# A change to a kernel

A Trainium2 kernel in raw Bass. Each change is traced through the code before it is run; then its result is given, and at the end why.

## The inputs

From the reference program:

~~~python
kernel_name = 'mk_adaln_ffn_d2_seqx_r8_31f2a5'
~~~

The reference program's inputs, by name, type and shape:

~~~text
x: float32 [4, 256, 256]
fside_BxSxS_0: float32 [4, 256, 256]
cond_512: float32 [4, 64]
L0_cond_w: float32 [256]
L0_cond_u: float32 [256]
L0_ffn_ln_w: float32 [256]
L0_ffn_ff_ln_w: float32 [256]
L0_ffn_wq: float32 [256, 2048]
L0_ffn_wk: float32 [256, 512]
L0_ffn_wv: float32 [256, 512]
L0_ffn_wo: float32 [2048, 256]
L0_ffn_gate_w: float32 [256, 8]
L0_ffn_w1: float32 [8, 256, 896]
L0_ffn_w3: float32 [8, 256, 896]
L0_ffn_w2: float32 [8, 896, 256]
L1_cond_w: float32 [256]
L1_cond_u: float32 [256]
L1_ffn_w_gate: float32 [704, 256]
L1_ffn_w_up: float32 [704, 256]
L1_ffn_w_down: float32 [256, 704]
L1_ffn_up_reorder_index: int32 [256]
L1_ffn_down_reorder_index: int32 [704]
~~~

## The kernel

This version passes the check below. Parts that the changes do not touch are left out, as marked.

~~~python
import numpy as np
import concourse.bass as bass
from concourse import mybir
from contextlib import ExitStack
F32 = mybir.dt.float32
F16 = mybir.dt.float16
BF16 = mybir.dt.bfloat16
I32 = mybir.dt.int32
U32 = mybir.dt.uint32
ALU = mybir.AluOpType
ACT = mybir.ActivationFunctionType
AX = mybir.AxisListType
P = 128
B, S, D = 4, 256, 256
TT = S // P
NT = B * TT
C = D // P
H, KVH, HD = 16, 4, 128
NE, FF = 8, 896
FC = FF // P
FA, FB = 4 * P, FF - 4 * P
MT = 2 * B * S // P + NE - 1
SLOTS = MT * P
WEXP = C * FF * 2 + FC * D
RING = 3
INTER = 704
IQ = 88
NI = INTER // IQ
IH = INTER // 2
WS = 64.0
EPS = 1e-5
QKV = (H + 2 * KVH) * HD
# ... lines 33 to 39 stand in the diff
FP8_MAX = 448.0
MAGIC = 1.5 * 2.0 ** 20
FP8_LEAST = 2.0 ** -6
def constants():
    pos = np.arange(S, dtype=np.float32)
# ... lines 45 to 50 left out
    before = (np.arange(P)[:, None] < np.arange(P)[None, :]).astype(np.float32)
    iota = np.tile(np.arange(NE, dtype=np.float32), (P, 1))
    tiles = np.tile(np.arange(MT, dtype=np.float32), (P, 1))
# ... lines 54 to 57 left out
def build(nc, t, out):
    ctx = ExitStack()
    with ctx:
        def sb(name, shape, dt=F32):
            return ctx.enter_context(nc.sbuf_tensor(name, shape, dt))
        def sem(name):
            return ctx.enter_context(nc.semaphore(name))
# ... lines 65 to 71 left out
        before = con[:, P + BLK:2 * P + BLK]
# ... lines 73 to 92 left out
        areg = sb("areg", [P, 4096 + 4096 + 2048 + 8192])
# ... lines 94 to 106 left out
        cond_buf = (recurrence_buffers(10240), recurrence_buffers(6912))
        x_in = sb("x_in", [P, B, TT * D])
# ... lines 109 to 115 left out
        ysb = cut(areg, 3712, 2 * D).rearrange("p (k n) -> p k n", k=2)
# ... lines 117 to 122 left out
        qtT = cut(areg, 5216, NI * P // 2, BF16).rearrange("p (c n) -> p c n", c=NI)
# ... lines 124 to 128 left out
        x0 = sb("x0", [P, NT, D])
        ratio1 = sb("ratio1", [P, NT, D])
        fT = ratio1[:, :, :].rearrange("p (b i) n -> p b (i n)", b=B)
        x1 = x0
        wln = sb("wln", [P, C])
        ffln = sb("ffln", [P, D])
        wu = sb("wu", [P, 4, C])
        cond = sb("cond", [P, B, 64])
        tf = sb("tf", [P, 6, B])
# ... lines 138 to 145 stand in the diff
        ssq = sb("ssq", [P, 3, NT])
        srow = cut(areg, 14240, 2 * INTER + D)
        q1w = cut(areg, 15904, C * INTER, BF16).rearrange("p (m c n) -> p m c n", m=2, c=C)
        q1d = cut(areg, 17312, NI * D // 2, BF16).rearrange("p (c n) -> p c n", c=NI)
        hot_place = cut(breg, 2048, NT * P, F16).rearrange("p (k n) -> p k n", n=P)
        hot_tile = cut(breg, 4096, NT * MT, F16).rearrange("p (k n) -> p k n", n=MT)
# ... lines 152 to 154 left out
        wmax = sb("wmax", [P, NI])
        winv = sb("winv", [P, NI])
        wscale = sb("wscale", [P, 3, NI])
        didx = sb("didx", [IQ, NI], I32)
# ... lines 159 to 162 left out
        pw = ctx.enter_context(nc.psum_tensor("pw", [P, 512], F32))
        rt = sb("rt", [P, 14, NT * NE])
# ... lines 165 to 171 left out
        exi = sb("exi", [P, 2, NE], I32)
        slotf = sb("slotf", [P, 2, NT])
        sloti = sb("sloti", [P, 2, NT], I32)
        cmp = sb("cmp", [P, MT * NE])
        tmap = sb("tmap", [P, 1, MT])
        tmi = sb("tmi", [1, MT], I32)
        endi = sb("endi", [1, NE], I32)
        identb = sb("identb", [P, P], BF16)
        rs = sb("rs", [P, 10, NT])
        place = sb("place", [P, 2, 2 * NT], I32)
        placef = sb("placef", [P, 2, 2 * NT])
        row_ids = sb("row_ids", [P, MT], I32)
        h2_dram = nc.dram_tensor("h2_dram", (NT * P, D), F32).ap()
        scale_dram = nc.dram_tensor("scale_dram", (2 * INTER + D,), F32).ap()
# ... lines 186 to 192 stand in the diff
            "score_done max_done nmax_done exp_done recip_done norm_done norm2_done pT_done pThi_done pTlo_done "
            "av_done ohi_done olo_done wo_done x1a_done "
            "ssq2_ready rstd2_ready h2_ready h2T_done h2T_copied gate_tile d_ready ge_ready mk_ready rank_done tmap_ready "
            "hot_ready ids_done ids_ready identb_ready "
            "rq_ready rqT_done rq_copied ratio1_copied wscale_ready xsum_ready "
# ... lines 198 to 202 left out
        s_f = [sem(f"f_in{b}") for b in range(B)]
        s_x = [sem(f"x_in{b}") for b in range(B)]
        s_w = [sem(f"w_in{k}") for k in range(RING)]
        s_xs = [sem(f"xs_in{k}") for k in range(4)]
        s_y = [sem(f"y_out{k}") for k in range(2)]
# ... lines 208 to 212 left out
        def load_expert(eng, e):
# ... lines 214 to 227 left out
        def _(sp):
# ... lines 229 to 243 left out
            for b in range(B):
                sp.dma_start(x_in[:, b].rearrange("p (i d) -> p i d", i=TT), tokens(t["x"], b)).then_inc(s_x[b], 16)
# ... lines 246 to 261 left out
            for e in range(NE):
                if e >= RING:
                    last = sp.value_load(endi[0:1, e - RING:e - RING + 1], min_val=1, max_val=MT + 1)
# ... lines 265 to 267 left out
                sp.sem_inc(s["w_ready"], 1)
# ... lines 269 to 273 left out
        def wo_bank(n):
            return pw[:, 0:D] if n % 2 else po[:, 0:D] if n < 4 else pt2[:, 0, 0:D]
        def attention_steps(eng, step, middle, beside=None):
            for u in range(LAG):
                step(u, u % 2)
                if beside and u < 4:
                    beside(u)
            with eng.Fori(0, H // 2) as i:
                step(i * 2 + LAG, LAG % 2)
                step(i * 2 + LAG + 1, 1 - LAG % 2)
            middle()
            with eng.Fori(0, (H - LAG) // 2) as i:
                step(i * 2 + H + LAG, LAG % 2)
# ... lines 287 to 310 stand in the diff
        def _(pe):
            pe.wait_ge(s["ident_in"], 16)
            for b in range(B):
                pe.wait_ge(s_f[b], 16)
                if b >= 2:
                    pe.wait_ge(s["fT_copied"], b - 1)
                for c in range(C):
                    for i in range(TT):
                        last = nc.tensor.transpose(pb[b % 2][:, c * S + i * P:c * S + (i + 1) * P],
                                                   f_tok[:, b, i, c * P:(c + 1) * P], ident)
                last.then_inc(s["fT_done"], 1)
            def ratio_transposes(n):
                pe.wait_ge(s["ratT_ready"], n + 1)
                if n >= 2:
                    pe.wait_ge(s["x0_ready"], n - 1)
                for i in range(TT):
                    for c in range(C):
                        last = nc.tensor.transpose(sc2[:, n % 2, i * D + c * P:i * D + (c + 1) * P],
                                                   cond_buf[0][4][:, c * S + i * P:c * S + (i + 1) * P], ident)
# ... lines 330 to 342 left out
            def split_products(bank, w, m, first=True, final=True):
                order = ((0, 0), (0, 1), (1, 0))
# ... lines 345 to 354 left out
            pe.wait_ge(s["hlo_done"], B)
            pe.wait_ge(s["hi_done"], B)
            pe.wait_ge(s["qkvhi_done"], 1)
            pe.wait_ge(s["qkvlo_done"], 1)
            pe.wait_ge(s["fT_copied"], B)
# ... lines 360 to 432 left out
            def step(u, parity):
                if within(u, 0):
                    pe.wait_ge(s["swap_done"], KU + u - 1)
                    proj(None, pb[parity], (u % H) * HD, u // H)
                if within(u, 2):
                    scores(u - 2, parity)
                if within(u, 4):
                    prob_transposes(u - 4, parity)
                if within(u, 5):
                    weighted_values(u - 5, 1 - parity)
            pe.wait_ge(s["vlo_done"], NT)
            pe.wait_ge(s["x0_ready"], B)
# ... lines 445 to 456 left out
            def ratio_piece(b, i, bank):
                pe.wait_ge(s["ratT_ready"], B + b + 1)
# ... lines 459 to 463 left out
            def weight_piece(m, kc, half, bank):
# ... lines 465 to 469 left out
                if (kc, half) == (1, 1):
                    last.then_inc(s["rqT_done"], 1)
            def down_piece(hc, half, bank):
# ... lines 473 to 477 left out
            def x_transposes(n, k, piece=None):
                pe.wait_ge(s_xs[k], 16 * (n // 4 + 1))
                if not isinstance(n, int) or n >= 1:
                    pe.wait_ge(s["xT_copied"], n)
                if piece:
                    piece(po)
                for c in range(C):
                    last = nc.tensor.transpose(po[:, c * P:(c + 1) * P], xs[k][:, c * P:(c + 1) * P], ident)
                last.then_inc(s["xT_done"], 1)
            def up(n, parity, base, part):
                lo, w = (0, FA) if part == 0 else (FA, FB)
                for m in range(2):
                    bank = (pb[m] if part == 0 else sc2[:, m])[:, 0:w]
                    for c in range(C):
                        last = nc.tensor.matmul(bank, xsT[:, parity, c * P:(c + 1) * P],
                                                wreg[:, bass.ds(base + (m * C + c) * FF + lo, w)], start=c == 0, stop=c == C - 1)
                last.then_inc(s["upa_done" if part == 0 else "upb_done"], 1)
            def h_transposes(n):
                pe.wait_ge(s["inner_b_done"], n + 1)
                if not isinstance(n, int) or n >= 1:
# ... lines 498 to 501 left out
            def down(n, parity, piece=None):
                pe.wait_ge(s["hTlo_done"], n + 1)
                pe.wait_ge(s["w2lo_done"], n + 1)
                if not isinstance(n, int) or n >= 1:
                    pe.wait_ge(s["y_copied"], n)
                if piece:
                    piece(pw)
                for c in range(FC):
                    last = split_products(pw[:, 0:D], lambda a: hhT[:, a, c, :], lambda a: w2s[parity][a][:, c, :], c == 0, c == FC - 1)
                last.then_inc(s["down_done"], 1)
            pe.wait_ge(s["tmap_ready"], 1)
            pe.wait_ge(s["identb_ready"], 1)
            pe.sem_inc(s["down_done"], 1)
            x_transposes(0, 0)
# ... lines 516 to 540 stand in the diff
                    pe.wait_ge(s["qxT_copied"], i)
                else:
                    pe.wait_ge(s["xT_copied"], MT)
                for c in range(C):
                    last = nc.tensor.transpose(po[:, :].bitcast(BF16)[:, c * P:(c + 1) * P], qx[:, i // 2 % 2, i % 2, c * P:(c + 1) * P], identb[:, :])
                last.then_inc(s["qxT_done"], 1)
            def gate_up(i):
# ... lines 548 to 551 left out
                else:
                    pe.wait_ge(s["inner_b_done"], MT)
# ... lines 554 to 560 left out
            def inner_transposes(i):
# ... lines 562 to 564 left out
                else:
                    pe.wait_ge(s["hTlo_done"], MT)
# ... lines 567 to 569 left out
            def down_quantised(i):
# ... lines 571 to 573 left out
                else:
                    pe.wait_ge(s["y_copied"], MT)
# ... lines 576 to 587 left out
        def _(act):
            links = [0]
            def link(ins):
                links[0] += 1
                ins.then_inc(s["act_link"], 1)
                act.wait_ge(s["act_link"], links[0])
# ... lines 594 to 598 left out
            def exponential_of_keys(n, parity, bufs):
                E = bufs[0][:, parity]
                first = bufs is cond_buf[0]
                act.wait_ge(s["kmin_ready" if first else "ku_ready"], n + 1)
# ... lines 603 to 607 left out
            def exponentials_of_batch(n, parity, bufs):
                exponential_of_keys(n, parity, bufs)
                exponential_of_sums(n, parity, bufs)
# ... lines 611 to 614 left out
            nc.scalar.activation(tf[:, 1, :], tf[:, 0, :], ACT.Exp, scale=-1.0).then_inc(s["tf_exp"], 1)
            link(nc.scalar.activation(dec[:, 0, :, :], wu[:, 0:4:2, :], ACT.Exp))
            nc.scalar.activation(dec[:, 1, :, :], dec[:, 0, :, :], ACT.Exp, scale=-1.0).then_inc(s["dec_exp"], 1)
# ... lines 618 to 621 left out
            for b in range(B):
                act.wait_ge(s_x[b], 16)
                nc.scalar.activation(sg[:, b, :], x_in[:, b, :], ACT.Sigmoid).then_inc(s["sg_exp"], 1)
            def split_high():
# ... lines 626 to 630 left out
                nc.scalar.activation(qkv16[:, 0, :, 20 * HD:], stage[:, :, 20 * HD:], ACT.Copy, scale=WS).then_inc(s["qkvhi_done"], 1)
# ... lines 632 to 684 left out
            def o_high(u):
                act.wait_ge(s["av_done"], u + 1)
                nc.scalar.copy(oT[:, 0, bass.ds(u % H, 1), :].rearrange("p a n -> p (a n)"), po[:, :]).then_inc(s["ohi_done"], 1)
            for n in range(KU):
                swap_halves(n, n % 2)
                act.wait_ge(s["v_done"], n + 1)
                nc.scalar.copy(v16[:, 0, n, :], (po, pw)[n % 2][:, :]).then_inc(s["vhi_done"], 1)
            def step(u, parity):
                if within(u, 3):
                    exponentials(u - 3, 1 - parity)
                if within(u, 4):
                    pT_high(u - 4, parity)
                if within(u, 0):
                    swap_halves(KU + u, parity)
                if within(u, 5):
                    o_high(u - 5)
            def wo_high(u):
                hs = slice(u * 4, u * 4 + 4)
                act.wait_ge(s["wo_in"], 16)
                nc.scalar.activation(wo16[:, 0, hs], stage_wo[:, hs], ACT.Copy, scale=WS).then_inc(s["wohi_done"], 1)
            attention_steps(act, step, lambda: act.wait_ge(s["wo_done"], NT // 2), wo_high)
            act.wait_ge(s["av_done"], QU)
            act.wait_ge(s["olo_done"], QU)
            def squares_of_tile(i):
                act.wait_ge(s["x1a_done"], i + 1)
                nc.scalar.activation(h2[:, i, :], x0[:, i, :], ACT.Square, accum_out=ssq[:, 0, i:i + 1]).then_inc(s["ssq2_ready"], 1)
# ... lines 711 to 722 left out
            def ratio_piece(b, i, bank):
# ... lines 724 to 726 left out
            def weight_piece(m, kc, half, bank):
# ... lines 728 to 732 left out
            def down_piece(hc, half, bank):
                last = nc.scalar.copy(q1d[0:IQ, half * (NI // 2):(half + 1) * (NI // 2), hc * P:(hc + 1) * P],
                                      bank[0:IQ, D:].bitcast(BF16).rearrange("p (c n) -> p c n", c=NI // 2))
                if (hc, half) == (1, 1):
                    last.then_inc(s["rq_copied"], 1)
            def copy_xT(n, parity, piece=None):
                act.wait_ge(s["xT_done"], n + 1)
                if piece:
                    piece(po)
                if not isinstance(n, int) or n >= 2:
                    act.wait_ge(s["upb_done"], n - 1)
                nc.scalar.copy(xsT[:, parity, :], po[:, 0:D]).then_inc(s["xT_copied"], 1)
            act.wait_ge(s["tmap_ready"], 1)
            act.wait_ge(s["h2_out"], 16 * NT)
            copy_xT(0, 0)
            def w2_high(n, parity):
                e = act.value_load(tmi[0:1, bass.ds(n, 1)], min_val=0, max_val=NE - 1)
                act.wait_ge(s["w_ready"], e + 1)
                if not isinstance(n, int) or n >= 2:
                    act.wait_ge(s["down_done"], n)
                nc.scalar.activation(w2s[parity][0].rearrange("p c n -> p (c n)"),
# ... lines 754 to 790 stand in the diff
                    act.wait_ge(s["qx_ready"], p)
                nc.scalar.activation(xsig, x1[:, 2 * p:2 * p + 2, :].rearrange("p i n -> p (i n)"), ACT.Sigmoid)\
                    .then_inc(s["sgx_ready"], 1)
            def copy_qxT(i):
# ... lines 795 to 798 left out
            def gate_of_tile(i):
                act.wait_ge(s["gate_ready"], i + 1)
                nc.scalar.activation(gsig, gate, ACT.Sigmoid, scale=rs[:, 3, i:i + 1]).then_inc(s["gsig_ready"], 1)
# ... lines 802 to 810 left out
            for i in range(NT):
# ... lines 812 to 814 left out
                nc.scalar.activation(tscaled, tval, ACT.Copy, scale=rs[:, 8, i:i + 1]).then_inc(s["scaled_ready"], 1)
# ... lines 816 to 822 left out
                nc.scalar.copy(qtT[0:IQ, :, :], pt2[0:IQ, 0, :].bitcast(BF16).rearrange("p (c n) -> p c n", c=NI)).then_inc(s["qtT_copied"], 1)
        @block.vector
        def _(dve):
            links = [0]
            V = nc.vector
            def link(ins):
                links[0] += 1
                ins.then_inc(s["dve_link"], 1)
                dve.wait_ge(s["dve_link"], links[0])
            def clamp_keys(b):
# ... lines 833 to 835 left out
                V.tensor_scalar(cond_buf[0][0][:, b % 2, 1, :], fT[:, b, :], 30.0, None, ALU.min).then_inc(s["kmin_ready"], 1)
            clamp_keys(0)
            dve.wait_ge(s["par_in"], 16 * 5)
            shifted_keys(V, cond_buf[0][1][:, 0], 0, 0)
            V.tensor_reduce(out=tf[:, 0, :], in_=cond[:, :, :], axis=AX.X, op=ALU.add).then_inc(s["tfsum"], 1)
            dve.wait_ge(s["tf_exp"], 1)
            link(V.tensor_scalar(tf[:, 2, :], tf[:, 1, :], 1.0, None, ALU.add))
            link(V.reciprocal(tf[:, 3, :], tf[:, 2, :]))
            V.tensor_scalar(tf[:, 4, :], tf[:, 3, :], 0.5, 0.5, ALU.mult, ALU.add)
            link(V.tensor_scalar(tf[:, 5, :], tf[:, 3, :], 0.2, 0.8, ALU.mult, ALU.add))
            dve.wait_ge(s["dec_exp"], 1)
            for l in range(2):
                for c in range(C):
# ... lines 849 to 857 stand in the diff
                    for k in range(2):
                        src = E[:, k, c * S:(c + 1) * S]
                        V.tensor_tensor_scan(out=fwd[:, k, c * S:(c + 1) * S], data0=a, data1=src, initial=0.0,
                                             op0=ALU.mult, op1=ALU.add)
                        last = V.tensor_tensor_scan(out=bwd[:, k, c * S:(c + 1) * S][:, ::-1], data0=a, data1=src[:, ::-1],
                                                    initial=0.0, op0=ALU.mult, op1=ALU.add)
                return last
            def mixing_ratio(b):
                E2, U2, fwd, bwd, rat = cond_buf[0]
                dve.wait_ge(s["e_ready"], b + 1)
                link(scans(E2[:, b % 2], fwd, bwd, lambda c: decay[:, 0, c, b:b + 1]))
                link(V.tensor_tensor(fwd[:, :, :], fwd[:, :, :], bwd[:, :, :], ALU.add))
                dve.wait_ge(s["u_ready"], b + 1)
                V.tensor_tensor(fwd[:, :, :], fwd[:, :, :], U2[:, b % 2], ALU.add).then_inc(s["u_used"], 1)
                dve.wait_ge(s["u_used"], b + 1)
                link(V.tensor_scalar(fwd[:, 1, :], fwd[:, 1, :], 1e-8, None, ALU.max))
                link(V.reciprocal(bwd[:, 1, :], fwd[:, 1, :]))
                if b >= 1:
                    dve.wait_ge(s["rat_done"], b)
                V.scalar_tensor_tensor(rat, fwd[:, 0, :], tf[:, 5, b:b + 1], bwd[:, 1, :], ALU.mult, ALU.mult)\
                    .then_inc(s["ratT_ready"], 1)
# ... lines 879 to 924 left out
            def times_sin(n):
                dve.wait_ge(s["swap_done"], n + 1)
                V.tensor_tensor(batches_of(t2[:, n % 2, :]), batches_of(t2[:, n % 2, :]),
                                rope_sin.rearrange("p (a n) -> p a n", a=1).to_broadcast([P, 2, S]), ALU.mult).then_inc(s["sin_done"], 1)
            def v_low(i):
                dve.wait_ge(s["vhi_done"], i + 1)
                V.tensor_tensor(v16[:, 1, i, :], (po, pw)[i % 2][:, :], v16[:, 0, i, :], ALU.subtract).then_inc(s["vlo_done"], 1)
# ... lines 932 to 941 left out
            def normalise(u, parity):
                dve.wait_ge(s["exp_done"], u + 1)
                V.reciprocal(sums[:, parity, 1, :], sums[:, parity, 0, :]).then_inc(s["recip_done"], 1)
# ... lines 945 to 950 left out
            def row_max(u, parity):
# ... lines 952 to 954 left out
                dve.sem_inc(s["dve_paused"], 1)
                for b in range(2):
                    for qb in range(2):
                        o, w = (0, P) if qb == 0 else (P, 2 * P)
                        k = 2 * b + qb
                        last = V.tensor_tensor_reduce(out=pr[:, parity, b, o:o + w], in0=sc2[:, b, o:o + w], in1=mask[:, o:o + w],
                                                      scale=1.0, scalar=-3e38, op0=ALU.add, op1=ALU.max,
# ... lines 962 to 968 left out
            def o_low(u):
                dve.wait_ge(s["ohi_done"], u + 1)
                V.tensor_tensor(oT[:, 1, bass.ds(u % H, 1), :].rearrange("p a n -> p (a n)"), po[:, :],
                                oT[:, 0, bass.ds(u % H, 1), :].rearrange("p a n -> p (a n)"), ALU.subtract).then_inc(s["olo_done"], 1)
            def step(u, parity):
                if within(u, 0):
                    rope(KU + u, parity)
                if within(u, 3):
                    normalise(u - 3, 1 - parity)
                if within(u, 2):
                    row_max(u - 2, parity)
                if within(u, 4):
                    pT_low(u - 4, parity)
                if within(u, 5):
                    o_low(u - 5)
            def residual(n):
                dve.wait_ge(s["wo_done"], n + 1)
                V.scalar_tensor_tensor(x0[:, n, :], wo_bank(n), 1.0 / (WS * WS), x0[:, n, :],
                                       ALU.mult, ALU.add).then_inc(s["x1a_done"], 1)
# ... lines 988 to 1019 left out
            V.tensor_tensor(MK, M1, M2, ALU.add).then_inc(s["mk_ready"], 1)
# ... lines 1021 to 1043 left out
            link(V.tensor_scalar(place[:, 1, :], slots, P - 1, None, ALU.bitwise_and))
            link(V.tensor_copy(placef[:, :, :], place[:, :, :]))
            def over(x, n):
                return x.rearrange("p (k a) -> p k a", a=1).to_broadcast([P, x.shape[1], n])
            link(V.tensor_tensor(hot_tile, iota_t.rearrange("p (a n) -> p a n", a=1).to_broadcast([P, 2 * NT, MT]),
                                 over(placef[:, 0, :], MT), ALU.is_equal))
            for k in range(2):
                V.tensor_tensor(hot_tile[:, k * NT:(k + 1) * NT], hot_tile[:, k * NT:(k + 1) * NT], over(token_id, MT), ALU.mult)
            for k in range(2):
                V.tensor_tensor(hot_place[:, k * NT:(k + 1) * NT], iota_p.rearrange("p (a n) -> p a n", a=1).to_broadcast([P, NT, P]),
                                over(placef[:, 1, k * NT:(k + 1) * NT], P), ALU.is_equal).then_inc(s["hot_ready"], 1)
            cmpv = cmp[:, :].rearrange("p (t e) -> p t e", e=NE)
            link(V.tensor_tensor(cmpv, ex8[:, 2:3, :].to_broadcast([P, MT, NE]),
                                 iota_t.rearrange("p (t a) -> p t a", a=1).to_broadcast([P, MT, NE]), ALU.is_le))
            link(V.tensor_reduce(out=tmap[:, 0, :], in_=cmpv, axis=AX.X, op=ALU.add))
            link(V.tensor_scalar(tmi[0:1, :], tmap[0:1, 0, :], float(NE - 1), None, ALU.min))
            dve.wait_ge(s["ids_done"], 1)
            V.tensor_copy(row_ids[:, :], pw[:, 0:MT]).then_inc(s["ids_ready"], 1)
            V.tensor_scalar(endi[0:1, :], ex8[0:1, 2, :], 1.0, None, ALU.add).then_inc(s["tmap_ready"], 1)
            V.tensor_copy(identb[:, :], ident).then_inc(s["identb_ready"], 1)
            def round_e4m3(link, dst, v, g):
                link(V.tensor_scalar(g.bitcast(I32), v.bitcast(I32), 0x7F800000, None, ALU.bitwise_and))
# ... lines 1066 to 1103 stand in the diff
                    link(V.tensor_scalar(g, g, FP8_LEAST, MAGIC, ALU.max, ALU.mult))
# ... lines 1105 to 1114 stand in the diff
                done = s["inner_a_done" if part == 0 else "inner_b_done"]
                dve.wait_ge(s["silu_a_done" if part == 0 else "silu_b_done"], n + 1)
                if part == 0 and (not isinstance(n, int) or n >= 1):
                    dve.wait_ge(s["hT_done"], n)
                V.tensor_tensor(hh[:, lo:hi], silu_out[:, lo:hi], b, ALU.mult).then_inc(done, 1)
            def w2_low(n, parity):
                e = dve.value_load(tmi[0:1, bass.ds(n, 1)], min_val=0, max_val=NE - 1)
                dve.wait_ge(s["w2hi_done"], n + 1)
                V.scalar_tensor_tensor(w2s[parity][1].rearrange("p c n -> p (c n)"),
                                       wreg[:, bass.ds((e % RING) * WEXP + 2 * C * FF, FC * D)], WS,
                                       w2s[parity][0].rearrange("p c n -> p (c n)"), ALU.mult, ALU.subtract).then_inc(s["w2lo_done"], 1)
            def hT_low(n):
                dve.wait_ge(s["hT_copied"], n + 1)
# ... lines 1128 to 1163 stand in the diff
            dve.wait_ge(s["scale_in"], 16)
            def combine(p):
                dve.wait_ge(s_g[p % 2], 64 * (p // 2 + 1))
                for k in range(2):
                    for i in (2 * p, 2 * p + 1):
                        last = V.scalar_tensor_tensor(x1[:, i, :], y12[:, k, i, :], gts[:, i, 3 + k:4 + k], x1[:, i, :], ALU.mult, ALU.add)
# ... lines 1170 to 1172 left out
            def scale_of_rows(at, value, i, n, done=None):
                r = [rs[:, at + k, i:i + n] for k in range(4)]
                link(V.tensor_reduce(out=r[0], in_=value, axis=AX.X, op=ALU.max, apply_absolute_value=True))
                link(V.reciprocal(r[3], r[0]))
                V.tensor_scalar(r[1], r[0], 1.0 / FP8_MAX, None, ALU.mult)
                last = V.tensor_scalar(r[2], r[3], FP8_MAX, None, ALU.mult)
# ... lines 1179 to 1236 left out
        def _(pool):
            G = nc.gpsimd
            links = [0]
            def link(ins):
                links[0] += 1
                ins.then_inc(s["pool_link"], 1)
                pool.wait_ge(s["pool_link"], links[0])
            link(G.memset(nhalf[:, :], -0.5))
            def rstd(first, count, done):
                link(G.tensor_scalar(ssq[:, 1, first:first + count], ssq[:, 0, first:first + count], 1.0 / D, EPS, ALU.mult, ALU.add))
                G.tensor_tensor(ssq[:, 2, first:first + count], ssq[:, 1, first:first + count], nhalf[:, 0:count], ALU.pow).then_inc(done, 1)
            def recurrence_inputs(l, b):
                n = l * B + b
                E, U = cond_buf[l][0][:, b % 2], cond_buf[l][1][:, b % 2]
                if l == 0:
                    pool.wait_ge(s["fT_copied"], b + 1)
                if n >= 2:
                    pool.wait_ge(s["u_used"], n - 1)
                if l == 0:
                    pool.wait_ge(s["ek_ready"], b + 1)
                    G.tensor_tensor(E[:, 0, :], E[:, 1, :], fT[:, b, :], ALU.mult).then_inc(s["e_ready"], 1)
                else:
                    G.tensor_scalar(E[:, 1, :], fT[:, b, :], 30.0, None, ALU.min)
                if n >= 1:
                    if n == 1:
                        pool.wait_ge(s["ku_ready"], 1)
                    shifted_keys(G, U, l, b)
                pool.wait_ge(s["uexp_ready"], n + 1)
                if l == 1:
                    G.tensor_tensor(E[:, 0, :], E[:, 1, :], fT[:, b, :], ALU.mult)
                link(G.tensor_tensor(U[:, 0, :], U[:, 1, :], fT[:, b, :], ALU.mult))
                G.tensor_tensor(U, U, E, ALU.subtract).then_inc(s["u_ready"], 1)
# ... lines 1269 to 1274 left out
            def rotated(n, parity, dst):
                pool.wait_ge(s["sin_done"], n + 1)
                G.tensor_tensor(dst, t1[:, parity, :], t2[:, parity, :], ALU.add).then_inc(s["radd_done"], 1)
            def rope_sum(n, parity):
                pool.wait_ge(s["swap_done"], n + 1)
                G.tensor_tensor(t2[:, parity, :].rearrange("p (b n) -> p b n", b=2), t2[:, parity, :].rearrange("p (b n) -> p b n", b=2),
                                rope_sin.rearrange("p (a n) -> p a n", a=1).to_broadcast([P, 2, S]), ALU.mult).then_inc(s["sin_done"], 1)
# ... lines 1282 to 1294 left out
            def step(u, parity):
                if within(u, 3):
                    normalise_second(u - 3, 1 - parity)
                if within(u, 0):
                    rope_sum(KU + u, parity)
# ... lines 1300 to 1302 left out
            def gather_rows(name):
                for c in range(NI):
                    G.indirect_dma_start(out=rows[0:IQ, c * D:(c + 1) * D], out_offset=None, in_=t[name],
                                         in_offset=bass.IndirectOffsetOnAxis(ap=didx[:, c:c + 1], axis=0)).then_inc(s["rows_in"], 16)
# ... lines 1307 to 1312 left out
            def gather_tiles(*tiles):
                for n in tiles:
                    if n >= 4:
                        pool.wait_ge(s["xT_done"], n - 3)
                    G.indirect_dma_start(out=xs[n % 4], out_offset=None, in_=h2_dram[:, :],
                                         in_offset=bass.IndirectOffsetOnAxis(ap=row_ids[:, n:n + 1], axis=0)).then_inc(s_xs[n % 4], 16)
            def send_scales(m):
                q, k, at = (IQ, NI, m * INTER) if m < 2 else (P, C, 2 * INTER)
                pool.wait_ge(s["wscale_ready"], m + 1)
                with nc.allow_non_contiguous_dma(reason="a scale of each partition"):
                    G.dma_start(scale_dram[at:at + q * k].rearrange("(k p) -> p k", p=q), wscale[0:q, m, 0:k]).then_inc(s["scale_out"], 16)
# ... lines 1324 to 1347 stand in the diff
            pool.wait_ge(s["u_used"], 2 * B)
            pool.wait_ge(s_y[0], 16 * ((MT + 1) // 2 + 1))
            pool.wait_ge(s_y[1], 16 * (MT // 2 + 1))
            def gather_pair(p):
                for i in (2 * p, 2 * p + 1):
                    for k in range(2):
                        G.indirect_dma_start(out=y12[:, k, i, :], out_offset=None, in_=ys_dram[:, :],
                                             in_offset=bass.IndirectOffsetOnAxis(ap=sloti[:, k, i:i + 1], axis=0)).then_inc(s_g[p % 2], 16)
            def add_input(i):
                pool.wait_ge(s["yo_read"], i + 1)
                G.tensor_tensor(yo[:, i % 2, :], yo[:, i % 2, :], x1[:, i, :], ALU.add).then_inc(s["yo_ready"], 1)
            def gate_times(i):
                pool.wait_ge(s["gsig_ready"], i + 1)
                G.tensor_tensor(gprods[i % 2], gate, gsig, ALU.mult)
                pool.wait_ge(s["up_ready"], i + 1)
                G.tensor_tensor(upvs[i % 2], upvs[i % 2], srow[:, INTER:2 * INTER], ALU.mult).then_inc(s["p_ready"], 1)
# ... lines 1364 to 1391 left out
~~~

## The check

Each version is built for the chip and then run in the instruction-level simulator with its race detector on. The run must end, and the outputs must be finite and agree with the reference within bounds. A version can fail by a data race, a semaphore race, a deadlock, NaN or inf, wrong values, a read of memory that it has not written, or a refusal by the build. The simulator fills memory that was never written with NaN and refuses most reads of bytes that still belong to an earlier tile.

## Change 1, to the kernel above

~~~diff
--- before.py
+++ after.py
@@ -33,7 +33,6 @@
 PAIR = 2 * S
 KU = 2 * KVH
 QU = 2 * H
-ROUND = 8
 LAG = 5
 SCALE = float(HD) ** -0.5
 BLK = 3 * P
@@ -138,8 +137,6 @@
         dec = sb("dec", [P, 2, 2, C])
         decay = sb("decay", [P, 2, C, B])
         gate_w = sb("gate_w", [P, C, NE])
-        cond1 = sb("cond1", [P, B, C + 1])
-        cond1b = sb("cond1b", [P, 2, C + 1])
         mx = sb("mx", [P, 2, 2, 4])
         sums = sb("sums", [P, 2, 2, 4])
         nhalf = sb("nhalf", [P, 4])
@@ -186,7 +183,7 @@
         ys_dram = nc.dram_tensor("ys_dram", (SLOTS, D), F32).ap()
         names = (
             "ident_in con_in par_in norm_in qkv_in wo_in didx_in rows_in h2_out scale_out scale_in "
-            "act_link dve_link pool_link side_link dve_paused "
+            "act_link dve_link pool_link dve_paused "
             "fT_done fT_copied kmin_ready ek_ready e_ready tfsum tf_exp dec_exp sg_exp ku_ready uexp_ready u_ready u_used "
             "ratT_ready rat_done x0_ready ssq_ready rstd_ready xn_ready hTp_done hi_done hlo_done "
             "qkvhi_done qkvlo_done wohi_done wolo_done proj_done rope_done swap_done sin_done radd_done v_done vhi_done vlo_done "
@@ -287,24 +284,16 @@
                 step(i * 2 + H + LAG + 1, 1 - LAG % 2)
             for u in range(H + LAG + (H - LAG) // 2 * 2, QU + LAG):
                 step(u, u % 2)
-        def expert_steps(eng, step, ratio_piece, weight_piece, down_piece):
-            def bound(f, *a):
+        def side_pieces(ratio, weight, down):
+            def piece(f, *a):
                 return lambda bank: f(*a, bank)
-            step(0, 0)
-            with eng.Fori(0, 2) as i:
-                for k in range(ROUND):
-                    pieces = {4: [bound(ratio_piece, i * 2, h) for h in range(2)],
-                              5: [bound(weight_piece, i, 0, h) for h in range(2)],
-                              6: [bound(weight_piece, i, 1, h) for h in range(2)],
-                              7: [bound(ratio_piece, i * 2 + 1, h) for h in range(2)]}.get(k, (None, None))
-                    step(i * ROUND + (k + 1), (k + 1) % 2, pieces, (i, k))
-            first = 2 * ROUND + 1
-            step(first, 1)
-            step(first + 1, 0)
-            for k in range(2):
-                step(first + 2 + k, 1 - k, [bound(down_piece, k, h) for h in range(2)])
-            for n in range(first + 4, MT + 1):
-                step(n, n % 2)
+            x_slot = {4: piece(weight, 0, 0, 1), 5: piece(weight, 0, 1, 1), 7: piece(ratio, 0, 0), 10: piece(weight, 1, 0, 1),
+                      11: piece(weight, 1, 1, 1), 13: piece(ratio, 1, 0), 16: piece(ratio, 2, 0), 19: piece(down, 0, 1),
+                      20: piece(down, 1, 1)}
+            y_slot = {3: piece(weight, 0, 0, 0), 4: piece(weight, 0, 1, 0), 7: piece(ratio, 0, 1), 9: piece(weight, 1, 0, 0),
+                      10: piece(weight, 1, 1, 0), 13: piece(ratio, 1, 1), 16: piece(ratio, 2, 1), 18: piece(down, 0, 0),
+                      19: piece(down, 1, 0), 22: piece(ratio, 3, 0), 23: piece(ratio, 3, 1)}
+            return x_slot, y_slot
         def within(u, lag):
             return not isinstance(u, int) or lag <= u < QU + lag
         @block.tensor
@@ -516,25 +505,24 @@
             def tile_base(n):
                 e = pe.value_load(tmi[0:1, bass.ds(n, 1)], min_val=0, max_val=NE - 1)
                 return e, (e % RING) * WEXP
-            def tile_step(n, parity, pieces=(None, None), place=None):
-                fixed = isinstance(n, int)
-                if not fixed or n < MT:
+            x_slot, y_slot = side_pieces(ratio_piece, weight_piece, down_piece)
+            for n in range(MT + 1):
+                parity = n % 2
+                if n < MT:
                     e, base = tile_base(n)
                     pe.wait_ge(s["w_ready"], e + 1)
                     pe.wait_ge(s["xT_copied"], n + 1)
-                    if not fixed or n >= 1:
+                    if n >= 1:
                         pe.wait_ge(s["inner_a_done"], n)
                     up(n, parity, base, 0)
-                if not fixed or n >= 1:
+                if n >= 1:
                     h_transposes(n - 1)
-                if not fixed or n < MT:
-                    if not fixed or n + 1 < MT:
-                        k = (n + 1) % 4 if fixed else (place[1] + 2) % 4
-                        x_transposes(n + 1, k, pieces[0])
+                if n + 1 < MT:
+                    x_transposes(n + 1, (n + 1) % 4, x_slot.get(n))
+                if n < MT:
                     up(n, parity, base, 1)
-                if not fixed or n >= 1:
-                    down(n - 1, 1 - parity, pieces[1])
-            expert_steps(pe, tile_step, ratio_piece, weight_piece, down_piece)
+                if n >= 1:
+                    down(n - 1, 1 - parity, y_slot.get(n))
             def quantised_transposes(i):
                 pe.wait_ge(s["qx_ready"], i // 2 + 1)
                 if i >= 1:
@@ -754,37 +742,38 @@
                                      wreg[:, bass.ds((e % RING) * WEXP + 2 * C * FF, FC * D)], ACT.Copy, scale=WS).then_inc(s["w2hi_done"], 1)
             for k in range(2):
                 act.sem_inc(s_y[k], 16)
-            def tile_step(n, parity, pieces=(None, None), place=None):
-                fixed = isinstance(n, int)
-                if place and place[1] in (0, 3):
-                    k = place[1] // 3
-                    exponentials_of_batch(place[0] * 2 + (B + k), k, cond_buf[1])
-                if not fixed or n < MT:
+            x_slot, y_slot = side_pieces(ratio_piece, weight_piece, down_piece)
+            exponentials_at = {0: 0, 5: 1, 8: 2, 14: 3}
+            for n in range(MT + 1):
+                parity = n % 2
+                if n in exponentials_at:
+                    b = exponentials_at[n]
+                    exponentials_of_batch(B + b, b % 2, cond_buf[1])
+                if n < MT:
                     act.wait_ge(s["upa_done"], n + 1)
-                    if not fixed or n >= 1:
+                    if n >= 1:
                         act.wait_ge(s["inner_b_done"], n)
                     nc.scalar.activation(silu_out[:, 0:FA], pb[0][:, :], ACT.Silu).then_inc(s["silu_a_done"], 1)
-                if not fixed or n >= 1:
+                if n >= 1:
                     act.wait_ge(s["hT_done"], n)
-                    if not fixed or n >= 2:
+                    if n >= 2:
                         act.wait_ge(s["down_done"], n)
                     nc.scalar.copy(hhT[:, 0, 0:4, :], pt2[:, 0, :].rearrange("p (c n) -> p c n", c=4))
                     nc.scalar.copy(hhT[:, 0, 4:FC, :], pt2[:, 1, 0:FB].rearrange("p (c n) -> p c n", c=FC - 4)).then_inc(s["hT_copied"], 1)
-                if not fixed or n + 1 < MT:
-                    copy_xT(n + 1, 1 - parity, pieces[0])
-                if not fixed or n < MT:
+                if n + 1 < MT:
+                    copy_xT(n + 1, 1 - parity, x_slot.get(n))
+                if n < MT:
                     w2_high(n, parity)
                     act.wait_ge(s["upb_done"], n + 1)
                     nc.scalar.activation(silu_out[:, FA:FF], sc2[:, 0, 0:FB], ACT.Silu).then_inc(s["silu_b_done"], 1)
-                if not fixed or n >= 1:
+                if n >= 1:
                     act.wait_ge(s["down_done"], n + 1)
-                    if pieces[1]:
-                        pieces[1](pw)
+                    if n in y_slot:
+                        y_slot[n](pw)
                     act.wait_ge(s_y[1 - parity], 16 * ((n + 1) // 2))
                     nc.scalar.activation(ysb[:, 1 - parity, :], pw[:, 0:D], ACT.Copy, scale=1.0 / WS).then_inc(s["y_copied"], 1)
                     act.wait_ge(s["y_copied"], n)
-                    act.dma_start(ys_dram[bass.ds((n - 1) * P, P), :], ysb[:, 1 - parity, :]).then_inc(s_y[1 - parity], 16)
-            expert_steps(act, tile_step, ratio_piece, weight_piece, down_piece)
+                    act.dma_start(ys_dram[(n - 1) * P:n * P, :], ysb[:, 1 - parity, :]).then_inc(s_y[1 - parity], 16)
             def input_gate(p):
                 act.wait_ge(s["x1_ready"], p + 1)
                 if p >= 1:
@@ -849,9 +838,6 @@
                     last = V.tensor_scalar(decay[:, l, c, :], tf[:, 4, :], dec[:, 1, l, c:c + 1], None, ALU.mult)
             link(last)
             clamp_keys(1)
-            for c in range(C):
-                V.tensor_copy(cond1[:, :, c], decay[:, 1, c, :])
-            V.tensor_copy(cond1[:, :, C], tf[:, 5, :])
             def scans(E, fwd, bwd, decay_of):
                 for c in range(C):
                     a = decay_of(c).to_broadcast([P, S])
@@ -1066,38 +1052,51 @@
                 link(V.tensor_scalar(g, g, FP8_LEAST, MAGIC, ALU.max, ALU.mult))
                 link(V.tensor_tensor(v, v, g, ALU.add))
                 return V.tensor_tensor(dst, v, g, ALU.subtract)
-            def recurrence_pieces(b, parity, link):
+            def recurrence_pieces(b):
                 E2, U2, fwd, bwd, rat = cond_buf[1]
-                n = B + b
-                def recur():
-                    link(V.tensor_copy(cond1b[:, parity, :], cond1[:, bass.ds(b, 1), :].rearrange("p a n -> p (a n)")))
+                n, parity = B + b, b % 2
+                def channel_scans(c):
+                    a = decay[:, 1, c, b:b + 1].to_broadcast([P, S])
+                    for k in range(2):
+                        src = E2[:, parity, k, c * S:(c + 1) * S]
+                        V.tensor_tensor_scan(out=fwd[:, k, c * S:(c + 1) * S], data0=a, data1=src, initial=0.0,
+                                             op0=ALU.mult, op1=ALU.add)
+                        last = V.tensor_tensor_scan(out=bwd[:, k, c * S:(c + 1) * S][:, ::-1], data0=a, data1=src[:, ::-1],
+                                                    initial=0.0, op0=ALU.mult, op1=ALU.add)
+                    return last
+                def first_scans():
                     dve.wait_ge(s["u_ready"], n + 1)
-                    dve.sem_inc(s["dve_paused"], 1)
-                    link(scans(E2[:, parity], fwd, bwd, lambda c: cond1b[:, parity, c:c + 1]))
+                    if b >= 1:
+                        dve.wait_ge(s["ratT_ready"], n)
+                    channel_scans(0)
+                def second_scans():
+                    link(channel_scans(1))
                 def add():
                     link(V.tensor_tensor(fwd[:, :, :], fwd[:, :, :], bwd[:, :, :], ALU.add))
                     V.tensor_tensor(fwd[:, :, :], fwd[:, :, :], U2[:, parity], ALU.add).then_inc(s["u_used"], 1)
                     dve.wait_ge(s["u_used"], n + 1)
                     link(V.tensor_scalar(fwd[:, 1, :], fwd[:, 1, :], 1e-8, None, ALU.max))
+                def invert(c):
+                    return V.reciprocal(bwd[:, 1, c * S:(c + 1) * S], fwd[:, 1, c * S:(c + 1) * S])
                 def divide():
-                    link(V.reciprocal(bwd[:, 1, :], fwd[:, 1, :]))
+                    link(invert(1))
                     dve.wait_ge(s["rat_done"], n)
-                    V.scalar_tensor_tensor(rat, fwd[:, 0, :], cond1b[:, parity, C:C + 1], bwd[:, 1, :], ALU.mult, ALU.mult)\
+                    V.scalar_tensor_tensor(rat, fwd[:, 0, :], tf[:, 5, b:b + 1], bwd[:, 1, :], ALU.mult, ALU.mult)\
                         .then_inc(s["ratT_ready"], 1)
-                return [recur, add, divide]
-            def weight_pieces(m, link):
-                down = isinstance(m, int)
+                return [first_scans, second_scans, add, lambda: invert(0), divide]
+            def weight_pieces(m):
+                down = m == 2
                 q, k, n = (P, C, INTER) if down else (IQ, NI, D)
                 r, g = rows[0:q, 0:k * n], grid[0:q, 0:k * n]
                 r3 = r.rearrange("p (k n) -> p k n", k=k)
                 wm, wi = (w[0:q, 0:k] for w in (wmax, winv))
                 def scale():
-                    dve.wait_ge(s["rows_in"], 32 * NI + 16 if down else m * (16 * NI) + 16 * NI)
+                    dve.wait_ge(s["rows_in"], 32 * NI + 16 if down else (m + 1) * (16 * NI))
                     link(V.tensor_reduce(out=wm, in_=r3, axis=AX.X, op=ALU.max, apply_absolute_value=True))
                     link(V.reciprocal(wi, wm))
-                    ws = wscale[0:q, 2, 0:k] if down else wscale[0:q, bass.ds(m, 1), 0:k].rearrange("p a k -> p (a k)")
-                    V.tensor_scalar(ws, wm, 1.0 / FP8_MAX, None, ALU.mult).then_inc(s["wscale_ready"], 1)
+                    V.tensor_scalar(wscale[0:q, m, 0:k], wm, 1.0 / FP8_MAX, None, ALU.mult).then_inc(s["wscale_ready"], 1)
                     link(V.tensor_scalar(wi, wi, FP8_MAX, None, ALU.mult))
+                def divide():
                     link(V.tensor_tensor(r3, r3, wi.rearrange("p (k a) -> p k a", a=1).to_broadcast([q, k, n]), ALU.mult))
                 def grids():
                     link(V.tensor_scalar(g.bitcast(I32), r.bitcast(I32), 0x7F800000, None, ALU.bitwise_and))
@@ -1105,10 +1104,10 @@
                 def round_up():
                     link(V.tensor_tensor(r, r, g, ALU.add))
                 def round_down():
-                    if down:
-                        dve.wait_ge(s["rqT_done"], 2)
+                    if m >= 1:
+                        dve.wait_ge(s["rqT_done"], m)
                     V.tensor_tensor(rq[0:q, 0:k * n], r, g, ALU.subtract).then_inc(s["rq_ready"], 1)
-                return [scale, grids, round_up, round_down]
+                return [scale, divide, grids, round_up, round_down]
             def silu(n, part):
                 lo, hi = (0, FA) if part == 0 else (FA, FF)
                 b = pb[1][:, 0:FA] if part == 0 else sc2[:, 1, 0:FB]
@@ -1128,36 +1127,22 @@
                 V.tensor_tensor(hhT[:, 1, 0:4, :], pt2[:, 0, :].rearrange("p (c n) -> p c n", c=4), hhT[:, 0, 0:4, :], ALU.subtract)
                 V.tensor_tensor(hhT[:, 1, 4:FC, :], pt2[:, 1, 0:FB].rearrange("p (c n) -> p c n", c=FC - 4), hhT[:, 0, 4:FC, :],
                                 ALU.subtract).then_inc(s["hTlo_done"], 1)
-            def tile(n, parity, pieces=()):
-                for part in range(2):
-                    silu(n, part)
-                    if part == 0 and (not isinstance(n, int) or n >= 1):
-                        hT_low(n - 1)
-                    if part == 1:
-                        w2_low(n, parity)
-                    if part < len(pieces) and pieces[part]:
-                        pieces[part]()
-            tile(0, 0)
-            LINKS = 17
-            with dve.Fori(0, 2) as i:
-                round_links = [0]
-                def round_link(ins):
-                    round_links[0] += 1
-                    ins.then_inc(s["side_link"], 1)
-                    dve.wait_ge(s["side_link"], i * LINKS + round_links[0])
-                w = weight_pieces(i, round_link)
-                r0 = recurrence_pieces(i * 2, 0, round_link)
-                r1 = recurrence_pieces(i * 2 + 1, 1, round_link)
-                order = [(w[0], None), (w[1], w[2]), (r0[0], r0[1]), (r0[2], None), (w[3], r1[0]), (r1[1], None), (r1[2], None), ()]
-                for k in range(ROUND):
-                    tile(i * ROUND + (k + 1), (k + 1) % 2, order[k])
-                assert round_links[0] == LINKS, round_links
-            w = weight_pieces(2, link)
-            tile(2 * ROUND + 1, 1, w[0:2])
-            tile(2 * ROUND + 2, 0, w[2:4])
-            with dve.Fori(0, (MT - 2 * ROUND - 3) // 2) as i:
-                for k in range(2):
-                    tile(i * 2 + 2 * ROUND + 3 + k, 1 - k)
+            r0, r1, r2, r3 = (recurrence_pieces(b) for b in range(B))
+            w0, w1, w2 = (weight_pieces(m) for m in range(3))
+            beside_a = {1: w0[1], 2: w0[3], 5: r0[2], 6: r0[4], 7: w1[1], 8: w1[3], 11: r1[2], 12: r1[4], 14: r2[2], 15: r2[4],
+                        16: w2[1], 17: w2[3], 20: r3[2], 21: r3[4]}
+            beside_b = {0: w0[0], 1: w0[2], 2: w0[4], 3: r0[0], 4: r0[1], 5: r0[3], 6: w1[0], 7: w1[2], 8: w1[4], 9: r1[0], 10: r1[1],
+                        11: r1[3], 12: r2[0], 13: r2[1], 14: r2[3], 15: w2[0], 16: w2[2], 17: w2[4], 18: r3[0], 19: r3[1], 20: r3[3]}
+            for n in range(MT):
+                silu(n, 0)
+                if n >= 1:
+                    hT_low(n - 1)
+                if n in beside_a:
+                    beside_a[n]()
+                silu(n, 1)
+                w2_low(n, n % 2)
+                if n in beside_b:
+                    beside_b[n]()
             hT_low(MT - 1)
             dve.wait_ge(s["xsum_ready"], 1)
             dve.wait_ge(s["ratio1_copied"], B)
@@ -1324,24 +1309,26 @@
             gather_tiles(0, 1, 2, 3)
             recurrence_inputs(1, 0)
             gather_tiles(4, 5, 6)
-            recurrence_inputs(1, 1)
-            gather_tiles(7, 8)
             pool.wait_ge(s["rq_ready"], 1)
             gather_rows("L1_ffn_w_up")
-            gather_tiles(9, 10)
+            gather_tiles(7)
+            recurrence_inputs(1, 1)
             send_scales(0)
+            gather_tiles(8, 9, 10, 11)
             recurrence_inputs(1, 2)
-            gather_tiles(11, 12, 13)
-            recurrence_inputs(1, 3)
-            gather_tiles(14, 15, 16)
+            gather_tiles(12, 13)
             pool.wait_ge(s["rq_ready"], 2)
             G.dma_start(rows[:, 0:C * INTER].rearrange("p (c n) -> p c n", c=C),
                         t["L1_ffn_w_down"].rearrange("(c p) n -> p c n", p=P)).then_inc(s["rows_in"], 16)
             send_scales(1)
-            gather_tiles(17, 18)
-            G.tensor_tensor(x0[:, :, :].rearrange("p i n -> p (i n)"), x0[:, :, :].rearrange("p i n -> p (i n)"),
-                            x_in[:, :, :].rearrange("p b n -> p (b n)"), ALU.add).then_inc(s["xsum_ready"], 1)
-            gather_tiles(19, 20, 21, 22)
+            gather_tiles(14, 15, 16, 17)
+            recurrence_inputs(1, 3)
+            for b in range(B):
+                gather_tiles(18 + b)
+                last = G.tensor_tensor(x0[:, TT * b:TT * (b + 1), :].rearrange("p i n -> p (i n)"),
+                                       x0[:, TT * b:TT * (b + 1), :].rearrange("p i n -> p (i n)"), x_in[:, b, :], ALU.add)
+            last.then_inc(s["xsum_ready"], 1)
+            gather_tiles(22)
             send_scales(2)
             pool.wait_ge(s["scale_out"], 48)
             G.dma_start(srow[:, :], scale_dram.rearrange("(a n) -> a n", a=1).to_broadcast([P, 2 * INTER + D])).then_inc(s["scale_in"], 16)
~~~

### Trace

1. Hunks in diff order.
 - Constants: `ROUND` goes. Buffers `cond1` and `cond1b` go, and semaphore `side_link` goes.
 - `expert_steps` becomes `side_pieces`, two dicts of pieces keyed by step; banks `po` (x) and `pw` (y).
 - PE and ACT: the loops over tiles are unrolled, n = 0..23 (MT = 16+7 = 23). ACT exponentials move to steps 0, 5, 8, 14.
 - DVE: the copies into `cond1` go. `recurrence_pieces` has five parts reading `decay` and `tf`, without `dve_paused`. `weight_pieces` has five parts with a new `rqT_done` wait. Pieces are placed by `beside_a`/`beside_b`.
 - Pool: gathers, recurrences and scales are reordered; the `x0` sum is split in four.

2. Do PE and ACT visit the same pieces in the same bank? PE calls `x_transposes(n + 1, (n + 1) % 4, x_slot.get(n))` and ACT calls `copy_xT(n + 1, 1 - parity, x_slot.get(n))`; both are guarded by n+1 < 23, and the largest x key is 20. PE calls `down(n - 1, 1 - parity, y_slot.get(n))`; ACT uses `y_slot[n](pw)` for n ≥ 1, with largest key 23. In both programs x precedes y within a step. Weight m=0 runs y3 (0,0), x4 (0,1), y4 (1,0), x5 (1,1). Weight m=1 runs y9, x10, y10, x11, and down runs y18, x19, y19, x20. So (1,1) comes last each time, which `if (kc, half) == (1, 1)` and the `rq_copied` increment need. Ratios run x7/y7, x13/y13, x16/y16, y22/y23, half 0 before half 1. No piece is missing or repeated: 4+4+4+8 = 20 entries.

3. Can a `pw` piece overwrite unread data? At step 19 PE's `down(18)` waits `y_copied` ≥ 18. ACT's step 18 reads the piece, then issues the copy whose completion makes `y_copied` 18. ScalarE is strict FIFO, so the piece read has ended. ACT reads after `down_done` ≥ n+1: the initial increment plus n downs. On `po`, PE waits `xT_copied` n before the piece, and ACT's piece precedes the copy. The piece's transposes precede `start=c == 0` in `pw`; the Trainium skill (PSUM) says such a start clears bits, not data, so columns D: survive.

4. `weight_pieces` order on DVE. m=0: b0 scale, a1 divide, b1 grids, a2 round_up, b2 round_down. m=1: b6, a7, b7, a8, b8. m=2: b15, a16, b16, a17, b17. Each a-slot precedes the b-slot of its tile, so parts 0..4 run in order. Could `rq` be overwritten before PE reads it? `if m >= 1: dve.wait_ge(s["rqT_done"], m)` covers it: 1 comes from x5 and is needed at b8; 2 comes from x11 and is needed at b17. Rows: "up" is gathered only after `rq_ready` 1, and the down weights after 2. Waits are 128, 256 and 32·8+16 = 272, equal to everything issued by then. The first gather into `rows` lies before the printed hunk.

5. `recurrence_pieces`. r0 runs b3, b4, a5, b5, a6; r1 runs b9, b10, a11, b11, a12; r2 runs b12, b13, a14, b14, a15; r3 runs b18, b19, a20, b20, a21. r1's divide at a12 precedes r2's first scans at b12. `first_scans` has no link: does `add` see channel 0? `link(channel_scans(1))` waits on a later instruction of the same FIFO engine, whose completion follows the earlier ones. `invert(0)` is likewise covered by `link(invert(1))` before the product reads `bwd[:, 1, :]`. The next batch overwrites `bwd` only after `ratT_ready` ≥ n: for b=1, 5, given by r0's product. `rat` is guarded by `rat_done` n.

6. Removed copies: does `decay[:, 1, c, b]` hold the layer-1 value? It is written in the l loop before `link(last)`; `tf[:, 5, :]` is linked. Both live in their own buffers, and `b` is now a constant, so no dynamic slice is needed. The removed `dve_paused` increment has no printed waiter.

7. Pool against the others, first trips. Tiles 0–3 need no `xT_done`. `recurrence_inputs(1, 0)` raises keys for ACT step 0 and waits for the exponentials there, which come before that step's tile work. Tiles 4, 5, 6 need `xT_done` 1, 2, 3, the last from PE step 1. `rq_ready` 1 comes at b2, needing up to PE step 2, which takes tile 3. Closed without a cycle.

8. Middle trips. Tile 7 needs `xT_done` 4. `recurrence_inputs(1, 1)` waits for ACT step 5; PE meanwhile needs tiles up to 5 or 6 and has 7. `gather_tiles(8, 9, 10, 11)` ends on `xT_done` 8 (PE step 6). `recurrence_inputs(1, 2)` needs `u_used` 5 (a5) and ACT step 8; tile 8 is there for step 7. Tiles 12 and 13 need 9 and 10; `rq_ready` 2 comes at b8. Tiles 14–17 end on 14 (PE step 12, taking tile 13). `recurrence_inputs(1, 3)` needs `u_used` 6 (a11) and ACT step 14; tile 14 is there.

9. Last trips. Tiles 18–21 need 15–18 and 22 needs 19, from PE step 17. `send_scales(2)` needs b15, after all gathers are issued. DVE b9 needs `u_ready` 6 (ACT step 5), b12 needs 7 (step 8), b18 needs 8 (step 14). PE x7, x13, x16, y22 need ratios from a6, a12, a15, a21. a15 needs `rat_done` 6 from y13, and a21 needs 7 from y16. Every wait points to an earlier step.

10. Reuse across batches. Pool rewrites parity 0 of E and U for batch 2 after `u_used` 5, which follows the linked scans and the U read. `ratio1` shares bytes with `fT`: batch b's ratio copy follows `ratT_ready`, which follows `u_ready` of b, so Pool has read that `fT`. The final Pool waits `u_used` 8 and the `s_y` totals still cover all reads.

11. The split `x0` sum: four disjoint pieces of 512 columns against `x_in[:, b, :]`. Only the last increments `xsum_ready`. Each Q7 core takes instructions in order, and the Trainium skill (GPSIMD) says completion needs all eight cores, so the last covers the first three on every partition.

12. Build. Unrolling gives 23 `value_load` calls on PE, ACT and DVE, against about 15 on PE before. Could registers run out? The printed lines set no limit; this stays a residual risk. Operands keep the forms used earlier (`to_broadcast` decay, `[P, 1]` scalar), and SBUF shrinks.

13. Weighing: no wait cycle, unordered reuse or misplaced piece was found. The riskiest new access is the earlier overwrite of `rq`, closed by `dve.wait_ge(s["rqT_done"], m)`; next is `first_scans` overwriting `bwd`, closed by `dve.wait_ge(s["ratT_ready"], n)`. The forecast is a pass, with hidden aliasing and register count as the remaining doubts.

Verdict before the run: it passes the check (chance of passing: 80 in 100).

### Result

The version passed the check. It also gave the right result on a Trainium2 chip.

## Why change 1 passed

A near version failed with a data race:

~~~text
RaceCondition: Single-core race (core 0)
WRITE(areg) without proper synchronization with prior op READ(areg) which is DVE instruction #781, but this WRITE is only synchronized with DVE instructions through #780.
[cut]
~~~

From that version to this one:

~~~diff
--- before.py
+++ after.py
@@ -34,5 +34,4 @@
 KU = 2 * KVH
 QU = 2 * H
-ROUND = 8
 LAG = 5
 SCALE = float(HD) ** -0.5
@@ -1068,4 +1067,6 @@
                 def first_scans():
                     dve.wait_ge(s["u_ready"], n + 1)
+                    if b >= 1:
+                        dve.wait_ge(s["ratT_ready"], n)
                     channel_scans(0)
                 def second_scans():
~~~

The fragile place is `fwd` and `bwd`, which every batch of layer 1 reuses. The product in `divide` reads `fwd[:, 0, :]` and `bwd[:, 1, :]` and is not linked; the next batch's `channel_scans(0)` writes both. What keeps it right is `dve.wait_ge(s["ratT_ready"], n)`. With n = B + b it waits for 5, 6 and 7, and that count is reached by the preceding batch's product.

The near version lacks exactly this wait. Its message says a write of `areg` is ordered only through DVE instruction #780, while #781 reads. That fits `link(invert(1))` as #780 and the product as #781. The likely pair is r1's product at `12: r1[4]` in `beside_a` and r2's `first_scans` at `12: r2[0]` in `beside_b`. Only `silu(12, 1)` and `w2_low` stand between them, and neither waits on the product. For r1 and r3 the links of `w1[0]` and `w2[0]` come between, so b = 2 is the exposed case.

The rule comes from the message and from the wait that mends it in the Vector program: for the race detector, issue order on the Vector engine does not order a later write behind an earlier read. The Trainium skill measures only the read-after-write case there. Whether the missing wait harms a chip: not run. The removed `ROUND` is unused.

The trace in hindsight. The forecast was right. Step 5 decided it: "The next batch overwrites `bwd` only after `ratT_ready` ≥ n: for b=1, 5" names the near version's wait and counts it correctly, and it places r1's divide at a12 before r2's scans at b12. Step 13 names that access second, after `rq`.

The 20 pieces, MT = 23, the row waits 128, 256 and 272, and the gather waits up to 19 all recount.

Step 6 (`dve_paused` waiters), step 9 (the increments of `rat_done`) and step 10 (aliasing) rest partly on left-out lines. The pass settles step 12's register doubt for this build, and the simulator saw no deadlock or race for the hidden aliasing.

To carry over. When a pipelined recurrence is cut into pieces and its scratch is reused by the next batch, check that the first write of each batch waits on the previous batch's last unlinked reader, even on the same Vector engine; unrelated links between them may cover some batches and not others.
